# A change to a kernel

A Trainium2 kernel in raw Bass. Each change is traced through the code before it is run; then its result is given, and at the end why.

## The inputs

From the reference program:

~~~python
kernel_name = 'mk_adj_resnorm_d4_adj_r2_1c5449'
~~~

The reference program's inputs, by name, type and shape:

~~~text
x: float32 [64, 128, 256]
adj: float32 [64, 128, 128]
nodemask: bool [64, 128]
L0_gnn_W: float32 [256, 512]
L1_gnn_Wq_w: float32 [256, 256]
L1_gnn_Wq_b: float32 [256]
L1_gnn_Wk_w: float32 [256, 256]
L1_gnn_Wk_b: float32 [256]
L1_gnn_Wv_w: float32 [256, 256]
L1_gnn_Wv_b: float32 [256]
L2_gnn_W_qkv: float32 [256, 1536]
L2_gnn_W_out: float32 [512, 256]
L2_gnn_b_out: float32 [256]
L3_gnn_Wv: float32 [256, 256]
L3_gnn_bv: float32 [256]
L3_gnn_aw: float32 [512, 1]
L3_gnn_ab: float32 [1]
L3_gnn_Wk: float32 [3, 256, 256]
L3_gnn_bk: float32 [3, 256]
~~~

## The kernel

This version passes the check below. Parts that the changes do not touch are left out, as marked.

~~~python
from contextlib import ExitStack
import numpy as np
import concourse.bass as bass
from concourse import mybir
F32 = mybir.dt.float32
F32R = mybir.dt.float32r
U8 = mybir.dt.uint8
ALU = mybir.AluOpType
ACT = mybir.ActivationFunctionType
AX = mybir.AxisListType
N = 128
D = 256
# ... lines 13 to 21 left out
BANK = {
    "m0": 7, "m1": 0, "aXT": 1, "aG": 4, "aV": 5, "aS": 3, "aPV0": 0, "aPV1": 4, "x2T": 4, "k0": 2, "k1": 0, "q0": 3,
    "q1": 7, "v0": 2, "v1": 7, "Se0": 6, "So0": 5, "Se1": 3, "So1": 0, "T00": 4, "T01": 7, "T10": 2, "T11": 3, "PV0": 4,
    "PV1": 7, "out": 5, "kXT": 5, "y20": 3, "y21": 6, "y010": 6, "y011": 1, "ksj": 0, "kT": 2,
}
DONE = """Lx0T LadjT0 Lx0 LadjT1 Lmask Ladj2 Ladj3 Sy mXhi mXlo mAhi mAlo mE0 mL0 mW1 mE1 mL1 mA1 mH1 mH2 mR mN aR aE aXT aXhi aXlo aXf
aGT aVlo aS aEx aP aPhi aPlo aPV1 aH1 aN x2T hXhi hXlo x2b k0 ek0 k1 ek1 q1 eq1 v1 ev1 gM ex exs mix S0 x00 M00 T00 eT00 x01 T01
eT01 PV0 ohi0 olo0 S1 E10 T10 x11 T11 eT11 PV1 ohi1 out1 hH1 hH2 hRs hN kXT kXhi kXlo ks y20 kyhi0 kylo0 Ty0 k1hi0 k1lo0 TT0 y21
kylo1 Ty1 k1hi1 k1lo1 kdg ksj kz kE kW kNm kT kThi kTlo kH1 kH2 yN""".split()
INNER_DONE = """mDeg mRdeg mSum mBn mRv aDen aRec aRden aBn aRsv gRow gM2 hR00 hR01 hR10 hR11 hBn hRsv kSc kSp kSl kDen kSum kBn kRsv kRsr""".split()
SETUP = "ident in_m in_p in_q in_a in_h in_k weights_mm weights_ev weights_hi weights_lo weights_pool gate edge_pe edge_act edge_dve edge_pool".split()
EDGE = {
# ... lines 34 to 39 left out
    ("aRs", 1): 1, ("aRs", 2): 2, ("kRs", 31): 3, ("kRs", 32): 4,
    ("TT1", 32): 17, ("kRs", 33): 5,
}
WEIGHT = {"pRow": 1, "pA": 2, "pCol": 3, "hiM": 1, "hiV": 2, "hiW": 3, "hiP": 4, "hiQ": 5, "hiK": 6, "hiO": 7, "hiH": 8, "loM": 1, "loV": 2, "loP": 3, "loO": 4, "bk3": 5, "loQ": 1, "loK": 2, "loW": 3, "loH": 4}
LOADS = {"m": 1, "p": 3, "q": 2, "a": 2, "h": 3, "k": 2 * HOPS}
def build(nc, x, xt, adj, adjt, mask, maskT, wm, wq, wk, wvT, bv, columns, wqkv, wout, bout, wkvT, kab, wk3, bk3_rows, out):
    pairs = x.shape[0] // G
    with ExitStack() as ctx:
        def sb(name, *shape, dt=F32):
            return ctx.enter_context(nc.sbuf_tensor(name, [128, *shape], dt))
        S = {n: ctx.enter_context(nc.semaphore(n)) for n in DONE + INNER_DONE + SETUP}
# ... lines 51 to 72 left out
        x0, x1, x1b, x2, x2b, x3 = (sb(n, G, D) for n in "x0 x1 x1b x2 x2b x3".split())
# ... lines 74 to 137 left out
        def _(sp):
# ... lines 139 to 198 left out
            def last_Sy(p, g, count):
                sp.wait_ge(S["yN"], count)
                gate()
                sp.dma_start(og[p][:, g], y[:, g]).then_inc(S["Sy"], 16)
            def do_Sy(p):
                sp.wait_ge(S["yN"], p + 1)
# ... lines 205 to 220 left out
        def _(pool):
            def mark(instruction, edge):
                if edge:
                    instruction.then_inc(S["edge_pool"], 1)
# ... lines 225 to 242 left out
            def loQ():
                for c in range(C):
                    last = low(Wqkv, wqkv_in[:, c, 0], (every, c, 0), "hiQ")
                last.then_inc(S["weights_pool"], 1)
            def loK():
                for c in range(C):
                    last = low(Wqkv, wqkv_in[:, c, 1], (every, c, 1), "hiK")
                last.then_inc(S["weights_pool"], 1)
            def loW():
                for c in range(C):
                    last = low(Wqkv, wqkv_in[:, c, 2], (every, c, 2), "hiW")
                last.then_inc(S["weights_pool"], 1)
            def loH():
                for i in range(2):
                    low(Wy01, wk3_in[:, i], (every, every, slice(i * D, (i + 1) * D)), "hiH")
                low(Wy2, wk3_in[:, 2], (every, every, slice(0, D)), "hiH").then_inc(S["weights_pool"], 1)
# ... lines 259 to 269 left out
            def do_x1b(n):
                before("aH1", n)
                pool.tensor_tensor(x1b[:], x1[:], bv_bc[:].unsqueeze(1).broadcast_to([128, G, D]), ALU.add)
# ... lines 273 to 325 left out
            def last_kRs(g, count):
# ... lines 327 to 333 left out
                pool.tensor_tensor(shift["k"][:, own], shift["k"][:, own], rstd["k"][:, own], ALU.mult).then_inc(S["edge_pool"], 1)
# ... lines 335 to 337 left out
            loW(); do_aP(2); do_mix(1); pool.wait_ge(S["in_h"], 16 * LOADS["h"]); do_x2b(1); do_mR(3); do_aPlo(2); do_mXlo(4)
# ... lines 339 to 351 left out
        def _(pe):
            def mark(instruction, edge):
                if edge:
                    instruction.then_inc(S["edge_pe"], 1)
# ... lines 356 to 395 left out
            def warm(name, count):
                for _ in range(count):
                    pe.matmul(bank_of(name)[:], Wm[0][:, 0, 0:128], Wm[0][:, 0], start=True, stop=True)
# ... lines 399 to 457 left out
            def do_mW0(n, edge=False):
                pe.wait_ge(S["mXlo"], n)
                mark(mean_weights(0), edge)
# ... lines 461 to 469 left out
            def do_aXT(n):
                pe.wait_ge(S["mN"], n)
                transposes("aXT", x1).then_inc(S["aXT"], 1)
            def do_aG(n, edge=False):
                pe.wait_ge(S["aXlo"], n)
# ... lines 475 to 479 left out
            def do_aV(n, edge=False):
                for g in range(G):
                    for c in range(C):
                        mm = product3(bank_of("aV")[:, g * D:(g + 1) * D], node_part("a", c, g), part(Wv, every, c), c == 0, c == C - 1)
                mark(mm, edge)
# ... lines 485 to 490 left out
            def do_aPV0(n):
                pe.wait_ge(S["aVlo"], n)
                pe.wait_ge(S["aPlo"], n)
                product3(bank_of("aPV0")[:, 0:D + 2], part(aP, every, 0), part(av, every, 0))
            def do_aPV1(n):
                product3(bank_of("aPV1")[:, 0:D + 2], part(aP, every, 1), part(av, every, 1)).then_inc(S["aPV1"], 1)
# ... lines 497 to 510 left out
            def do_v1(n):
                heads_v(1).then_inc(S["v1"], 1)
            def do_S0(n):
                pe.wait_ge(S["ek0"], n)
                heads_scores(0).then_inc(S["S0"], 1)
# ... lines 516 to 527 left out
            def do_T10(n):
                heads_transpose(1, 0).then_inc(S["T10"], 1)
            def do_T11(n):
                heads_transpose(1, 1).then_inc(S["T11"], 1)
            def do_PV1(n):
                pe.wait_ge(S["eT11"], n)
                heads_values(1).then_inc(S["PV1"], 1)
            def do_out1(n):
                heads_out(1).then_inc(S["out1"], 1)
            def do_kXT(n, source=x3):
                pe.wait_ge(S["hN"], n)
                transposes("kXT", source).then_inc(S["kXT"], 1)
            def do_y20(n):
                hop_two(0).then_inc(S["y20"], 1)
            def do_y010(n):
                hops_zero_one(0)
            def do_Ty0(n):
                hop(0, slice(D, 2 * D), ky2).then_inc(S["Ty0"], 1)
            def do_TT0(n):
                pe.wait_ge(S["k1lo0"], n)
                hop(0, slice(0, D), ky1).then_inc(S["TT0"], 1)
            def do_y21(n):
                pe.wait_ge(S["kXlo"], n)
                hop_two(1).then_inc(S["y21"], 1)
            def do_y011(n):
                hops_zero_one(1)
            def do_Ty1(n):
                pe.wait_ge(S["kTlo"], n)
                hop(1, slice(D, 2 * D), ky2).then_inc(S["Ty1"], 1)
            def do_TT1(n):
                pe.wait_ge(S["k1lo1"], n)
                return hop(1, slice(0, D), ky1)
            def last_kT(n):
                pe.wait_ge(S["kNm"], n)
                pe.transpose(bank_of("kT")[:, N:2 * N], kt[:, 1], ident[:]).then_inc(S["kT"], 1)
                pe.wait_ge(S["kNm"], n + 1)
                pe.transpose(bank_of("PV0")[:, 0:N], kt[:, 0], ident[:]).then_inc(S["kT"], 1)
            def last_Ty0(count):
                pe.wait_ge(S["kTlo"], count)
                hop(0, slice(D, 2 * D), ky2).then_inc(S["Ty0"], 1)
            def do_ksj_plain(n):
                pe.wait_ge(S["ks"], n)
                for g in range(G):
                    mm = pe.matmul(bank_of("ksj")[:, g * N:(g + 1) * N], ks[:, g, 1:2].broadcast_to([128, 128]), ident[:], start=True, stop=True)
                mm.then_inc(S["ksj"], 1)
            def do_ksj(n):
                pe.wait_ge(S["kdg"], n)
                for t in range(2):
                    mm = pe.matmul(bank_of("ksj")[:, 0:G * N], ones_r[:], kdg[t][:].rearrange("p g n -> p (g n)"), start=t == 0, stop=t == 1)
                mm.then_inc(S["ksj"], 1)
            def do_kT(n):
                pe.wait_ge(S["kNm"], n)
                for g in range(G):
                    mm = pe.transpose(bank_of("kT")[:, g * N:(g + 1) * N], kt[:, g], ident[:])
                mm.then_inc(S["kT"], 1)
            pRow(); pe.wait_ge(S["weights_lo"], WEIGHT["loM"]); pe.wait_ge(S["mXlo"], 1); do_mW1(1)
            pe.wait_ge(S["weights_lo"], WEIGHT["loM"]); do_mW0(1, edge=True); pA(); pe.wait_ge(S["mAlo"], 1); do_mA1(1)
# ... lines 585 to 597 stand in the diff
            pe.wait_ge(S["edge_dve"], EDGE["M10", 1]); do_T10(1); pe.wait_ge(S["mH1"], 4); do_T01(1); pe.wait_ge(S["hXlo"], 2)
            do_k1(2); pe.wait_ge(S["eT01"], 1); do_q1(2); pe.wait_ge(S["aEx"], 3); pe.wait_ge(S["edge_dve"], EDGE["M11", 1])
            do_T11(1); do_T00(1); do_k0(2); do_PV0(1); do_PV1(1); do_q0(2, edge=True); do_aPV0(3)
            pe.wait_ge(S["weights_lo"], WEIGHT["loO"]); pe.wait_ge(S["olo0"], 1); do_out0(1); do_aPV1(3); do_aXT(4)
            pe.wait_ge(S["weights_lo"], WEIGHT["loO"]); pe.wait_ge(S["edge_dve"], EDGE["olo1", 1]); do_out1(1)
            pe.wait_ge(S["aH1"], 3); pe.wait_ge(S["edge_act"], EDGE["eq0", 2]); do_S1(2); pe.wait_ge(S["hH1"], 1); do_S0(2)
            do_v1(2); do_aG(4); do_kXT(1); do_mW1(5); pe.wait_ge(S["ev1"], 2); do_mW0(5, edge=True)
            pe.wait_ge(S["weights_pool"], WEIGHT["loH"]); pe.wait_ge(S["weights_lo"], WEIGHT["loP"]); do_y21(1)
            pe.wait_ge(S["weights_pool"], WEIGHT["loH"]); pe.wait_ge(S["weights_lo"], WEIGHT["loP"])
            pe.wait_ge(S["edge_dve"], EDGE["x10", 2]); do_y20(1); pe.wait_ge(S["weights_pool"], WEIGHT["loH"])
            pe.wait_ge(S["aXf"], 4); do_y011(1); do_v0(2, edge=True); do_mA1(5); do_mA0(5, edge=True)
            pe.wait_ge(S["weights_pool"], WEIGHT["loH"]); pe.wait_ge(S["ks"], 1); do_y010(1); pe.wait_ge(S["aGT"], 4); do_x2T(3)
            pe.wait_ge(S["kylo0"], 1); do_aS(4); pe.wait_ge(S["weights_hi"], WEIGHT["hiP"]); pe.wait_ge(S["mH1"], 5); do_ksj(1)
            do_aV(4); do_T01(2); pe.wait_ge(S["aEx"], 4); do_T11(2); pe.wait_ge(S["edge_dve"], EDGE["M10", 2]); do_T10(2)
            pe.wait_ge(S["kz"], 1); pe.wait_ge(S["hXlo"], 3); do_k1(3); pe.wait_ge(S["eT01"], 2); do_q1(3); do_kT(1); do_T00(2)
            pe.wait_ge(S["eT11"], 2); do_q0(3); do_Ty1(1); do_Ty0(1); do_PV0(2); do_PV1(2); do_TT1(1); do_TT0(1); do_aPV0(4)
            pe.wait_ge(S["olo0"], 2); do_out0(2); do_aPV1(4); pe.wait_ge(S["edge_dve"], EDGE["olo1", 2]); do_out1(2)
            with pe.Fori(5, pairs) as t:
                do_k0(t - 2); do_v1(t - 2); pe.wait_ge(S["hH1"], t - 3); pe.wait_ge(S["kH1"], t - 4); do_S0(t - 2); do_S1(t - 2)
                pe.wait_ge(S["ev1"], t - 2); do_mW0(t + 1); do_aXT(t); do_kXT(t - 3); do_v0(t - 2); pe.wait_ge(S["x11"], t - 2)
                do_mW1(t + 1); do_aG(t); do_mA0(t + 1); do_y21(t - 3); do_y20(t - 3); do_mA1(t + 1); pe.wait_ge(S["aXf"], t)
                do_y011(t - 3); do_aV(t); pe.wait_ge(S["aGT"], t); do_x2T(t - 1); pe.wait_ge(S["mH1"], t + 1); do_T01(t - 2)
                pe.wait_ge(S["kylo0"], t - 3); do_aS(t); pe.wait_ge(S["kylo1"], t - 3); do_y010(t - 3); do_ksj(t - 3)
                pe.wait_ge(S["eT01"], t - 2); do_q1(t - 1); pe.wait_ge(S["aEx"], t); do_T11(t - 2); do_T00(t - 2); do_T10(t - 2)
                pe.wait_ge(S["kz"], t - 3); do_k1(t - 1); do_PV0(t - 2); pe.wait_ge(S["eq1"], t - 1); do_PV1(t - 2); do_kT(t - 3)
                do_q0(t - 1); pe.wait_ge(S["ek1"], t - 1); do_aPV0(t); pe.wait_ge(S["olo0"], t - 2); do_aPV1(t); do_out0(t - 2)
                do_Ty1(t - 3); do_Ty0(t - 3); do_out1(t - 2); do_TT1(t - 3); do_TT0(t - 3)
            do_k0(30); do_v1(30); pe.wait_ge(S["kH1"], 28); do_S0(30); do_S1(30); do_aXT(32); do_kXT(29); do_v0(30); do_aG(32)
            do_y21(29); do_y20(29); pe.wait_ge(S["aXf"], 32); do_y011(29); do_aV(32); pe.wait_ge(S["aGT"], 32); do_x2T(31)
            do_T01(30); pe.wait_ge(S["kylo0"], 29); do_aS(32); pe.wait_ge(S["kylo1"], 29); do_y010(29); do_ksj(29)
            pe.wait_ge(S["eT01"], 30); do_q1(31); pe.wait_ge(S["aEx"], 32); do_T11(30); do_T00(30); do_T10(30)
            pe.wait_ge(S["kz"], 29); do_k1(31); do_PV0(30); do_PV1(30); do_kT(29); do_q0(31); pe.wait_ge(S["ek1"], 31)
            do_aPV0(32); pe.wait_ge(S["olo0"], 30); do_aPV1(32); do_out0(30); do_Ty1(29); do_Ty0(29); do_out1(30); do_TT1(29)
            do_TT0(29); do_k0(31); do_v1(31); pe.wait_ge(S["kH1"], 29); do_S0(31); do_S1(31); do_kXT(30); do_v0(31); do_y21(30)
            do_y20(30); do_y011(30); do_x2T(32); do_T01(31); pe.wait_ge(S["kylo1"], 30); do_y010(30); do_ksj(30)
            pe.wait_ge(S["eT01"], 31); do_q1(32); do_T11(31); do_T00(31); pe.wait_ge(S["edge_act"], EDGE["ev0", 31]); do_T10(31)
            pe.wait_ge(S["kz"], 30); do_k1(32); do_PV0(31); do_PV1(31); do_kT(30); do_q0(32); pe.wait_ge(S["olo0"], 31)
            do_out0(31); do_Ty1(30); do_Ty0(30); do_out1(31); do_TT1(30); do_TT0(30); do_k0(32); do_v1(32)
            pe.wait_ge(S["kH1"], 30); do_S0(32); do_S1(32); pe.wait_ge(S["x01"], 32); warm("kXT", 4); do_kXT(31); do_v0(32)
            pe.wait_ge(S["x00"], 32); warm("y21", 3); do_y21(31); do_y20(31); do_y011(31)
# ... lines 638 to 644 stand in the diff
        def _(act):
            def mark(instruction, edge):
                if edge:
                    instruction.then_inc(S["edge_act"], 1)
            def copy(dst, src):
                return act.activation(dst, src, ACT.Copy)
            def before(op, n, step=1):
                if not isinstance(n, int) or n > 1:
                    act.wait_ge(S[op], step * (n - 1))
            def hiM():
                act.wait_ge(S["in_m"], 16 * LOADS["m"])
                copy(Wm[0][:], wm_in)
                act.wait_ge(S["ident"], 3)
                copy(my[0][:, :, D:D + 2], ones[:].rearrange("p (g n) -> p g n", g=G)).then_inc(S["weights_hi"], 1)
            def hiV():
                act.wait_ge(S["in_a"], 16 * LOADS["a"])
                copy(Wv[0][:], wv_in)
                act.wait_ge(S["ident"], 3)
                copy(av[0][:, :, D:D + 2], ones[:].rearrange("p (g n) -> p g n", g=G)).then_inc(S["weights_hi"], 1)
            def hiP():
                act.wait_ge(S["weights_mm"], 3)
                copy(A[0][:], chunks(bank_A))
                copy(ones_r[:], ones[:, 0:1].broadcast_to([128, 128]))
                for i in range(2):
                    last = copy(Wy2[0][:, :, D + i], bank_cols[:, C:3 * C].rearrange("p (c v) -> p c v", c=C)[:, :, 1 - i])
                last.then_inc(S["weights_hi"], 1)
            def high_heads(i):
                act.wait_ge(S["in_h"], 16 * LOADS["h"])
                copy(Wqkv[0][:, :, i], wqkv_in[:, :, i]).then_inc(S["weights_hi"], 1)
            def hiQ():
                high_heads(0)
            def hiK():
                high_heads(1)
            def hiW():
                high_heads(2)
            def hiO():
                act.wait_ge(S["in_h"], 16 * LOADS["h"])
                act.activation(Wo[0][:], wo_in, ACT.Copy, scale=LA).then_inc(S["weights_hi"], 1)
            def hiH():
                act.wait_ge(S["in_k"], 16 * LOADS["k"])
                for i in range(2):
                    copy(Wy01[0][:, :, i * D:(i + 1) * D], wk3_in[:, i])
                copy(Wy2[0][:, :, 0:D], wk3_in[:, 2]).then_inc(S["weights_hi"], 1)
            def do_mXhi(n):
                act.wait_ge(S["Lx0T"], 16 * n)
                copy(xT["m"][0][:], x0T[:]).then_inc(S["mXhi"], 1)
            def do_mAhi(n):
                act.wait_ge(S["LadjT0"], 16 * n)
                copy(adjm[0][:], adj0T[:]).then_inc(S["mAhi"], 1)
            def do_mE0(n):
                copy(mx[:, 0], bank_of("m0")[:, 0:D])
                copy(my[0][:, 0, 0:D], bank_of("m0")[:, D:2 * D]).then_inc(S["mE0"], 1)
            def do_mE1(n):
                act.wait_ge(S["mW1"], n)
                copy(mx[:, 1], bank_of("m1")[:, 0:D])
                copy(my[0][:, 1, 0:D], bank_of("m1")[:, D:2 * D]).then_inc(S["mE1"], 1)
            def do_aE(n):
                act.wait_ge(S["aR"], n)
                act.activation(aer[:], ar[:], ACT.Exp, bias=cq_col[:, 0:1]).then_inc(S["aE"], 1)
            def do_aXhi(n):
                act.wait_ge(S["aXT"], n)
                copy(xT["a"][0][:], chunks(bank_of("aXT"))).then_inc(S["aXhi"], 1)
            def do_aXf(n):
                act.wait_ge(S["aXlo"], n)
                copy(x1T[:], chunks(bank_of("aXT"))).then_inc(S["aXf"], 1)
# ... lines 710 to 731 left out
            def do_eq1(n):
                act.wait_ge(S["q1"], n)
                act.activation(qT[:, 2:4], chunks(bank_of("q1")), ACT.Copy, scale=-(DH ** -0.5)).then_inc(S["eq1"], 1)
# ... lines 735 to 777 left out
            def do_kXhi(n):
                act.wait_ge(S["kXT"], n)
                copy(xT["k"][0][:], chunks(bank_of("kXT"))).then_inc(S["kXhi"], 1)
# ... lines 781 to 783 left out
            def do_k1hi0(n):
                act.wait_ge(S["Ty0"], n)
                copy(ky1[0][:, 0], bank_of("y010")[:, D:2 * D]).then_inc(S["k1hi0"], 1)
            def do_kyhi1(n, edge=False):
                act.wait_ge(S["y21"], n)
                mark(copy(ky2[0][:, 1], bank_of("y21")[:, 0:D]), edge)
            def do_k1hi1(n):
                act.wait_ge(S["Ty1"], n)
                copy(ky1[0][:, 1], bank_of("y011")[:, D:2 * D]).then_inc(S["k1hi1"], 1)
# ... lines 793 to 806 left out
            def do_yN(n):
                before("Sy", n, 16)
                for g in range(G):
                    last = act.activation(y[:, g], hh["k"][:, g], ACT.Identity, bias=shift["k"][:, g:g + 1], scale=rstd["k"][:, g:g + 1])
                last.then_inc(S["yN"], 1)
# ... lines 812 to 819 left out
                act.wait_ge(S["kT"], count)
                copy(kT_[0][:, g], src).then_inc(S["kThi"], 1)
            def last_yN(n, g):
                before("Sy", n, 16)
                act.activation(y[:, g], hh["k"][:, g], ACT.Identity, bias=shift["k"][:, g:g + 1], scale=rstd["k"][:, g:g + 1]).then_inc(S["yN"], 1)
            do_mXhi(1); hiM(); do_mAhi(1); act.wait_ge(S["weights_hi"], WEIGHT["hiM"]); do_mE1(1)
            act.wait_ge(S["weights_hi"], WEIGHT["hiM"]); act.wait_ge(S["edge_pe"], EDGE["mW0", 1]); do_mE0(1); hiV(); do_mXhi(2)
            act.wait_ge(S["edge_pe"], EDGE["mA0", 1]); do_mAhi(2); hiW(); hiP(); act.wait_ge(S["edge_pe"], EDGE["mW0", 2])
            do_mE0(2); do_mE1(2); do_aXhi(1); do_mXhi(3); do_aXf(1); hiQ(); act.wait_ge(S["weights_lo"], WEIGHT["loP"])
            act.wait_ge(S["edge_pe"], EDGE["aG", 1]); do_aGT(1); do_ex(1); hiK(); do_aEx(1)
            act.wait_ge(S["weights_hi"], WEIGHT["hiV"]); act.wait_ge(S["edge_pe"], EDGE["aV", 1]); do_aVhi(1, edge=True)
            do_aPhi(1); act.wait_ge(S["weights_lo"], WEIGHT["loP"]); do_aE(1); do_aXhi(2); do_mE0(3)
            act.wait_ge(S["edge_pe"], EDGE["aV", 2]); do_aVhi(2); do_aXf(2); do_ex(2); act.wait_ge(S["edge_pe"], EDGE["aG", 2])
            do_aGT(2); do_mAhi(3); do_mE1(3); do_mXhi(4); do_hXhi(1); do_aEx(2); hiO(); do_aE(2); hiH(); do_aPhi(2)
            act.wait_ge(S["weights_mm"], WEIGHT["pCol"]); do_ek0(1); act.wait_ge(S["weights_lo"], WEIGHT["loM"])
            act.wait_ge(S["edge_pe"], EDGE["q0", 1]); do_eq0(1); act.wait_ge(S["weights_mm"], WEIGHT["pCol"])
            act.wait_ge(S["k1"], 1); do_ek1(1); act.wait_ge(S["weights_lo"], WEIGHT["loM"]); do_eq1(1); do_aXhi(3); do_aXf(3)
            do_mAhi(4); act.wait_ge(S["weights_lo"], WEIGHT["loV"]); do_ev1(1); do_E01(1, edge=True)
            act.wait_ge(S["edge_dve"], EDGE["x10", 1]); do_E10(1); act.wait_ge(S["edge_pe"], EDGE["aG", 3]); do_aGT(3)
            act.wait_ge(S["edge_pe"], EDGE["mW0", 4]); do_mE0(4); do_mE1(4); act.wait_ge(S["x00"], 1); do_E00(1); do_hXhi(2)
            act.wait_ge(S["weights_lo"], WEIGHT["loV"]); do_ev0(1, edge=True); do_E11(1, edge=True)
            act.wait_ge(S["weights_pool"], WEIGHT["loW"]); act.wait_ge(S["weights_lo"], WEIGHT["loO"]); do_eT01(1)
            act.wait_ge(S["weights_pool"], WEIGHT["loW"]); act.wait_ge(S["weights_lo"], WEIGHT["loO"]); do_eT10(1); do_aEx(3)
            do_aVhi(3, edge=True); do_mXhi(5); do_aPhi(3); do_eq1(2); act.wait_ge(S["weights_pool"], WEIGHT["loW"])
            act.wait_ge(S["weights_lo"], WEIGHT["loO"]); do_eT00(1); do_ek1(2); act.wait_ge(S["weights_pool"], WEIGHT["loW"])
            act.wait_ge(S["weights_lo"], WEIGHT["loO"]); do_eT11(1); do_ohi0(1); do_ohi1(1); do_ek0(2); do_mAhi(5); do_aE(3)
            act.wait_ge(S["edge_pe"], EDGE["q0", 2]); do_eq0(2, edge=True); do_aXhi(4); do_ev1(2); do_E01(2); do_kXhi(1)
            do_aXf(4); do_mE1(5); do_E11(2); act.wait_ge(S["edge_pe"], EDGE["mW0", 5]); do_mE0(5); do_kyhi0(1)
            do_kyhi1(1, edge=True); do_E10(2); do_aGT(4); do_E00(2); act.wait_ge(S["edge_pe"], EDGE["v0", 2]); do_ev0(2)
            do_hXhi(3); do_aEx(4); do_kz(1); do_eT01(2); do_aVhi(4, edge=True); do_eT10(2); do_kNm(1); do_eT11(2); do_kThi(1)
            do_eq1(3); do_eT00(2); do_aPhi(4); do_mAhi(6); do_ek1(3); do_k1hi1(1); do_k1hi0(1); do_ohi0(2); do_ohi1(2); do_mXhi(6)
            do_aE(4); do_eq0(3); do_ex(3); do_ek0(3); do_ev1(3); do_E01(3); do_aXhi(5); do_mE0(6); do_kXhi(2); do_aXf(5)
            do_E11(3); do_mE1(6); act.wait_ge(S["x00"], 3); do_E00(3); do_kyhi1(2); do_aGT(5); do_kyhi0(2); do_E10(3); do_hXhi(4)
            do_eT01(3); do_ev0(3); do_aEx(5); do_mXhi(7); do_aVhi(5); do_kz(2); act.wait_ge(S["T11"], 3); do_eT11(3); do_eT00(3)
            do_eT10(3); do_eq1(4); do_aPhi(5); do_kNm(2); act.wait_ge(S["k1"], 4); do_ek1(4); do_ohi0(3); do_yN(1); do_ohi1(3)
            do_kThi(2); do_aE(5); do_k1hi1(2); do_k1hi0(2); do_eq0(4); do_mAhi(7)
            with act.Fori(7, pairs) as t:
                do_ek0(t - 3); do_ev1(t - 3); do_ex(t - 3); do_E01(t - 3); do_aXhi(t - 1); do_mE0(t); do_kXhi(t - 4)
                do_E11(t - 3); do_mE1(t); do_aXf(t - 1); do_E10(t - 3); do_kyhi1(t - 4); do_kyhi0(t - 4); do_aGT(t - 1)
                do_E00(t - 3); do_hXhi(t - 2); do_eT01(t - 3); do_ev0(t - 3); do_mXhi(t + 1); do_aEx(t - 1); do_aVhi(t - 1)
                do_kz(t - 4); do_eq1(t - 2); do_eT00(t - 3); do_eT10(t - 3); do_eT11(t - 3); do_kNm(t - 4); do_aPhi(t - 1)
                do_aE(t - 1); do_ohi0(t - 3); do_ek1(t - 2); do_ohi1(t - 3); do_kThi(t - 4); do_yN(t - 5); do_mAhi(t + 1)
                do_k1hi1(t - 4); do_k1hi0(t - 4); do_eq0(t - 2)
            do_ek0(29); do_ev1(29); do_ex(29); do_E01(29); do_aXhi(31); do_mE0(32); do_kXhi(28); do_E11(29); do_mE1(32)
            do_aXf(31); do_E10(29); do_kyhi1(28); do_kyhi0(28); do_aGT(31); do_E00(29); do_hXhi(30); do_eT01(29); do_ev0(29)
            do_aEx(31); do_aVhi(31); do_kz(28); do_eq1(30); do_eT00(29); do_eT10(29); do_eT11(29); do_kNm(28); do_aPhi(31)
            do_aE(31); do_ohi0(29); do_ek1(30); do_ohi1(29); do_kThi(28); do_yN(27); do_k1hi1(28); do_k1hi0(28); do_eq0(30)
            do_ek0(30); do_ev1(30); do_ex(30); do_E01(30); do_aXhi(32); do_kXhi(29); do_E11(30, edge=True); do_aXf(32); do_E10(30)
            do_kyhi1(29); do_kyhi0(29); do_aGT(32); do_E00(30); do_hXhi(31); do_eT01(30); do_ev0(30); do_aEx(32); do_aVhi(32)
            do_kz(29); do_eq1(31); do_eT00(30); do_eT10(30); do_eT11(30); do_kNm(29); do_aPhi(32); do_aE(32); do_ohi0(30)
            do_ek1(31); do_ohi1(30); do_kThi(29); do_yN(28); do_k1hi1(29); do_k1hi0(29); do_eq0(31); do_ek0(31); do_ev1(31)
            do_ex(31); do_E01(31); do_kXhi(30); do_E11(31, edge=True); act.wait_ge(S["edge_dve"], EDGE["x10", 31]); do_E10(31)
            do_kyhi1(30); do_kyhi0(30); do_E00(31); do_hXhi(32); do_eT01(31); do_ev0(31, edge=True); do_kz(30); do_eq1(32)
            do_eT00(31); do_eT10(31); do_eT11(31); do_kNm(30); do_ohi0(31); do_ek1(32); do_ohi1(31); do_kThi(30); do_yN(29)
            do_k1hi1(30); do_k1hi0(30); do_eq0(32); do_ek0(32); do_ev1(32); do_ex(32); do_E01(32); do_kXhi(31)
            do_E11(32, edge=True); act.wait_ge(S["edge_dve"], EDGE["x10", 32]); do_E10(32); do_kyhi1(31); do_kyhi0(31)
            do_E00(32, edge=True); do_eT01(32); do_ev0(32, edge=True); do_kz(31); do_eT00(32); do_eT10(32); do_eT11(32)
# ... lines 877 to 883 stand in the diff
            def mark(instruction, edge):
                if edge:
                    instruction.then_inc(S["edge_dve"], 1)
            def gate():
                dve.sem_inc(S["gate"], 1)
            def before(op, n, step=1):
                if not isinstance(n, int) or n > 1:
                    dve.wait_ge(S[op], step * (n - 1))
            def low(pair, src, index, after):
                dve.wait_ge(S["weights_hi"], WEIGHT[after])
                return dve.tensor_tensor(pair[1][index], src, as_f32(pair[0][index]), ALU.subtract)
            def loM():
                low(Wm, wm_in, every, "hiM")
                low(my, ones[:].rearrange("p (g n) -> p g n", g=G), (every, every, slice(D, D + 2)), "hiM").then_inc(S["weights_lo"], 1)
            def loV():
                low(Wv, wv_in, every, "hiV")
                low(av, ones[:].rearrange("p (g n) -> p g n", g=G), (every, every, slice(D, D + 2)), "hiV").then_inc(S["weights_lo"], 1)
            def loP():
                dve.wait_ge(S["weights_hi"], WEIGHT["hiP"])
                dve.wait_ge(S["weights_mm"], 3)
                dve.tensor_copy(u_col[:], bank_cols[:, 0:C])
                dve.tensor_copy(cq_col[:], bank_cols[:, 3 * C:3 * C + 1])
                dve.wait_ge(S["in_q"], 16 * LOADS["q"])
                dve.tensor_scalar(ke2[:, 0:1], bank_cols[:, 3 * C + 1:3 * C + 2], kab_col[:, 0:1], None, ALU.add)
                dve.memset(ke2[:, 1:2], 0.0)
                dve.tensor_copy(wrow_bc[:], bank_rows[:, 0:D])
                for i in range(2):
                    low(Wy2, bank_cols[:, C:3 * C].rearrange("p (c v) -> p c v", c=C)[:, :, 1 - i], (every, every, D + i), "hiP")
                low(A, chunks(bank_A), every, "hiP").then_inc(S["weights_lo"], 1)
            def loO():
                dve.wait_ge(S["weights_hi"], WEIGHT["hiO"])
                dve.scalar_tensor_tensor(out=Wo[1][:], in0=wo_in, scalar=LA, in1=as_f32(Wo[0][:]), op0=ALU.mult,
                                         op1=ALU.subtract).then_inc(S["weights_lo"], 1)
            def bk3():
                dve.wait_ge(S["in_k"], 16 * LOADS["k"])
                dve.tensor_tensor(bk3_bc[:], bk3_in[:, 0], bk3_in[:, 1], ALU.add).then_inc(S["weights_ev"], 1)
                dve.wait_ge(S["weights_ev"], 1)
                dve.tensor_tensor(bk3_bc[:], bk3_bc[:], bk3_in[:, 2], ALU.add).then_inc(S["weights_lo"], 1)
            def do_mL0(n):
                dve.wait_ge(S["mE0"], n)
                dve.tensor_tensor(my[1][:, 0, 0:D], bank_of("m0")[:, D:2 * D], as_f32(my[0][:, 0, 0:D]), ALU.subtract).then_inc(S["mL0"], 1)
            def do_mL1(n):
                dve.wait_ge(S["mE1"], n)
                dve.tensor_tensor(my[1][:, 1, 0:D], bank_of("m1")[:, D:2 * D], as_f32(my[0][:, 1, 0:D]), ALU.subtract).then_inc(S["mL1"], 1)
            def do_mH1(n):
                dve.wait_ge(S["mA1"], n)
                for g in range(G):
                    last = dve.tensor_scalar(degmax[:, g:g + 1], bank_of(f"m{g}")[:, D:D + 1], EPS_DEG, None, ALU.max)
                last.then_inc(S["mDeg"], 1)
                dve.wait_ge(S["mDeg"], n)
                dve.reciprocal(rdeg[:], degmax[:]).then_inc(S["mRdeg"], 1)
                dve.wait_ge(S["mRdeg"], n)
                for g in range(G):
                    last = dve.scalar_tensor_tensor(out=msum[:, g], in0=bank_of(f"m{g}")[:, 0:D], scalar=rdeg[:, g:g + 1],
                                                    in1=mx[:, g], op0=ALU.mult, op1=ALU.add)
                last.then_inc(S["mH1"], 1)
            def do_mH2(n):
                dve.wait_ge(S["mH1"], n)
# ... lines 942 to 954 left out
            def do_mN(n):
                dve.wait_ge(S["mR"], n)
                before("aR", n)
                for g in range(G):
                    last = dve.tensor_scalar(x1[:, g], hh["m"][:, g], mv["m"][:, g, 0:1], rstd["m"][:, g:g + 1], ALU.subtract, ALU.mult)
                last.then_inc(S["mN"], 1)
            def do_aR(n):
                for g in range(G):
                    last = dve.tensor_tensor_reduce(aprod[:, g], x1[:, g], wrow_bc[:], 1.0, 0.0, ALU.mult, ALU.add, ar[:, g:g + 1])
                last.then_inc(S["aR"], 1)
            def do_aXlo(n):
                dve.wait_ge(S["aXhi"], n)
                dve.tensor_tensor(xT["a"][1][:], chunks(bank_of("aXT")), as_f32(xT["a"][0][:]), ALU.subtract).then_inc(S["aXlo"], 1)
# ... lines 968 to 1070 left out
            def do_hH1(n):
                dve.wait_ge(S["out1"], n)
                dve.tensor_tensor(hh["h"][:], bank_of("out")[:].rearrange("p (g n) -> p g n", g=G), x2b[:], ALU.add).then_inc(S["hH1"], 1)
            def do_hH2(n):
                dve.wait_ge(S["hH1"], n)
# ... lines 1076 to 1094 left out
            def do_kXlo(n):
                dve.wait_ge(S["kXhi"], n)
                dve.tensor_tensor(xT["k"][1][:], chunks(bank_of("kXT")), as_f32(xT["k"][0][:]), ALU.subtract).then_inc(S["kXlo"], 1)
# ... lines 1098 to 1109 left out
            def do_kylo1(n):
                dve.tensor_tensor(ky2[1][:, 1], bank_of("y21")[:, 0:D], as_f32(ky2[0][:, 1]), ALU.subtract).then_inc(S["kylo1"], 1)
# ... lines 1112 to 1128 left out
            def do_kH1(n):
                dve.wait_ge(S["TT0"], n)
                for g in range(G):
                    last = dve.tensor_tensor(ksum[:, g], bank_of(f"y01{g}")[:, 0:D], bk3_bc[:], ALU.add)
                last.then_inc(S["kH1"], 1)
            def do_kH2(n):
                dve.wait_ge(S["kH1"], n)
# ... lines 1136 to 1146 left out
                last.then_inc(S["kH2"], 1)
            def last_kW(n, g, count):
                dve.wait_ge(S["kz"], count)
                dve.tensor_tensor(kz[:, g], kl[:, g], kl5[:, g], ALU.max).then_inc(S["kE"], 1)
                dve.wait_ge(S["Ladj3"], 16 * n)
                dve.wait_ge(S["kE"], count)
                dve.tensor_tensor_reduce(kw[:, g], kz[:, g], adj3[:, g], 1.0, EPS_ROW, ALU.mult, ALU.add, kden[:, g:g + 1]).then_inc(S["kDen"], 1)
                dve.wait_ge(S["kDen"], count)
                dve.reciprocal(krden[:, g:g + 1], kden[:, g:g + 1]).then_inc(S["kW"], 1)
            def last_kTlo(g, count, src):
                dve.wait_ge(S["kThi"], count)
                dve.tensor_tensor(kT_[1][:, g], src, as_f32(kT_[0][:, g]), ALU.subtract).then_inc(S["kTlo"], 1)
            def last_kH(g, count):
                dve.tensor_tensor(ksum[:, g], bank_of(f"y01{g}")[:, 0:D], bk3_bc[:], ALU.add).then_inc(S["kH1"], 1)
                dve.wait_ge(S["kH1"], count)
                dve.scalar_tensor_tensor(out=hh["k"][:, g], in0=ksum[:, g], scalar=0.0, in1=x1[:, g], op0=ALU.max, op1=ALU.add).then_inc(S["kSum"], 1)
                dve.wait_ge(S["kSum"], count)
                dve.bn_stats(stats["k"][:, g], hh["k"][:, g]).then_inc(S["kBn"], 1)
                dve.wait_ge(S["kBn"], count)
                gate()
                dve.bn_aggr(mv["k"][:, g], stats["k"][:, g]).then_inc(S["kH2"], 1)
            loM(); do_mL1(1); do_mL0(1); dve.wait_ge(S["edge_pe"], EDGE["mA0", 1]); do_mH1(1); do_mH2(1); do_mN(1); loV(); loP()
            do_mL0(2); do_mL1(2); do_aXlo(1); dve.wait_ge(S["edge_pe"], EDGE["mA0", 2]); do_mH1(2); do_mH2(2)
            dve.wait_ge(S["weights_lo"], WEIGHT["loP"]); do_aR(1); do_mN(2); dve.wait_ge(S["edge_act"], EDGE["aVhi", 1])
            do_aVlo(1); do_aXlo(2); do_aH1(1); do_mL0(3); do_aH2(1, edge=True); do_aR(2)
            dve.wait_ge(S["edge_pool"], EDGE["aRs", 1]); do_aN(1); do_mL1(3); do_aVlo(2); do_hXlo(1)
            dve.wait_ge(S["edge_pe"], EDGE["mA0", 3]); do_mH1(3); do_mH2(3); loO(); do_mN(3); do_aH1(2); do_aXlo(3)
            dve.wait_ge(S["weights_pool"], WEIGHT["loW"]); do_x01(1); do_aH2(2, edge=True)
            dve.wait_ge(S["weights_pool"], WEIGHT["loW"]); dve.wait_ge(S["S1"], 1); do_x10(1, edge=True)
            dve.wait_ge(S["weights_pool"], WEIGHT["loW"]); do_x11(1); dve.wait_ge(S["weights_pool"], WEIGHT["loW"]); do_x00(1)
            dve.wait_ge(S["edge_act"], EDGE["E01", 1]); do_M01(1); dve.wait_ge(S["edge_pool"], EDGE["aRs", 2]); do_aN(2)
            do_mL0(4); do_mL1(4); do_M10(1, edge=True); do_mH1(4); do_hXlo(2); do_M00(1)
            dve.wait_ge(S["edge_act"], EDGE["E11", 1]); do_M11(1, edge=True); do_mH2(4); do_aR(3)
            dve.wait_ge(S["edge_act"], EDGE["aVhi", 3]); do_aVlo(3); do_olo0(1); bk3(); do_mN(4); do_olo1(1, edge=True); do_aH1(3)
            do_aXlo(4); do_hH1(1); do_hH2(1); dve.wait_ge(S["gM"], 2); do_x11(2); do_x01(2); do_hN(1); do_x00(2)
            do_aH2(3, edge=True); do_kXlo(1); do_x10(2, edge=True); do_mL1(5); do_M01(2); do_aN(3); do_mL0(5)
            dve.wait_ge(S["edge_act"], EDGE["kyhi1", 1]); do_kylo1(1); dve.wait_ge(S["weights_lo"], WEIGHT["loP"]); do_ks(1)
            do_M11(2); do_kylo0(1); dve.wait_ge(S["edge_pe"], EDGE["mA0", 5]); do_mH1(5); do_M10(2, edge=True); do_hXlo(3)
            do_kE(1); do_kW(1); do_M00(2); dve.wait_ge(S["edge_act"], EDGE["aVhi", 4]); do_aVlo(4); do_kTlo(1); do_mH2(5)
            do_aR(4); do_k1lo1(1); do_k1lo0(1); do_olo0(2); dve.wait_ge(S["weights_lo"], WEIGHT["bk3"]); do_kH1(1)
            do_olo1(2, edge=True); do_kH2(1); do_aH1(4); do_hH1(2); do_aH2(4); do_hH2(2); do_mN(5)
            with dve.Fori(5, pairs) as t:
                do_x01(t - 2); do_hN(t - 3); do_x11(t - 2); do_x10(t - 2); do_aXlo(t); do_x00(t - 2); do_mL0(t + 1)
                do_kXlo(t - 3); do_M01(t - 2); do_mL1(t + 1); do_M11(t - 2); do_aN(t - 1); do_mH1(t + 1); do_ks(t - 3)
                do_kylo0(t - 3); do_kylo1(t - 3); do_M10(t - 2); do_hXlo(t - 1); do_M00(t - 2); do_mH2(t + 1); do_kE(t - 3)
                do_kW(t - 3); do_aR(t); do_aVlo(t); do_mN(t + 1); do_olo0(t - 2); do_olo1(t - 2); do_kTlo(t - 3); do_aH1(t)
                do_k1lo1(t - 3); do_k1lo0(t - 3); do_aH2(t); do_hH1(t - 2); do_kH1(t - 3); do_hH2(t - 2); do_kH2(t - 3)
            do_x01(30); do_hN(29); do_x11(30); do_x10(30); do_aXlo(32); do_x00(30); do_kXlo(29); do_M01(30)
            dve.wait_ge(S["edge_act"], EDGE["E11", 30]); do_M11(30); do_aN(31); do_ks(29); do_kylo0(29); do_kylo1(29); do_M10(30)
            do_hXlo(31); do_M00(30); do_kE(29); do_kW(29); do_aR(32); do_aVlo(32); do_olo0(30); do_olo1(30); do_kTlo(29)
            do_aH1(32); do_k1lo1(29); do_k1lo0(29); do_aH2(32); do_hH1(30); do_kH1(29); do_hH2(30); do_kH2(29); do_x01(31)
            do_hN(30); do_x11(31); do_x10(31, edge=True); do_x00(31); do_kXlo(30); do_M01(31)
            dve.wait_ge(S["edge_act"], EDGE["E11", 31]); do_M11(31); do_aN(32); do_ks(30); do_kylo0(30); do_kylo1(30); do_M10(31)
            do_hXlo(32); do_M00(31); do_kE(30); do_kW(30); do_olo0(31); do_olo1(31); do_kTlo(30); do_k1lo1(30); do_k1lo0(30)
            do_hH1(31); do_kH1(30); do_hH2(31); do_kH2(30); do_x01(32); do_hN(31); do_x11(32); do_x10(32, edge=True); do_x00(32)
            do_kXlo(31); do_M01(32, edge=True); dve.wait_ge(S["edge_act"], EDGE["E11", 32]); do_M11(32); do_ks(31); do_kylo0(31)
            do_kylo1(31); do_M10(32); dve.wait_ge(S["edge_act"], EDGE["E00", 32]); do_M00(32); do_kE(31); do_kW(31); do_olo0(32)
# ... lines 1204 to 1210 stand in the diff
    import concourse.bacc as bacc
    from concourse.bass_utils import run_bass_kernel_spmd
    a = {n: np.asarray(v) for n, v in inputs.items()}
    a["nodemask"] = a["nodemask"].view(np.uint8)
    a["nodemask_T"] = a["nodemask"].T
    aw = a["L3_gnn_aw"][:, 0]
    vectors = (a["L1_gnn_Wq_b"], a["L1_gnn_Wk_b"], a["L3_gnn_bv"], aw[:D], aw[D:])
    a["columns"] = np.stack([v.reshape(C, 128) for v in vectors]).transpose(2, 0, 1)
    x, adj = a["x"], a["adj"]
    pairs = x.shape[0] // G
    a["x_T"] = x.reshape(pairs, G, N, C, 128).transpose(0, 4, 3, 1, 2).reshape(pairs, 128, C * G * N)
    a["adj_rows"] = adj.reshape(pairs, G, N, N).transpose(0, 2, 1, 3).reshape(pairs, N, G * N)
    a["adj_T"] = adj.reshape(pairs, G, N, N).transpose(0, 3, 1, 2).reshape(pairs, N, G * N)
    w = a["L0_gnn_W"]
    a["L0_gnn_W"] = np.concatenate([w[:, :D].T, w[:, D:].T], axis=1)
    a["L1_gnn_Wv_w"] = a["L1_gnn_Wv_w"].T
    a["L3_gnn_Wv"] = a["L3_gnn_Wv"].T
    a["L2_gnn_W_qkv"] = a["L2_gnn_W_qkv"].reshape(D, HEADS, 3, DH).transpose(0, 2, 1, 3).reshape(D, 3 * INNER)
    nc = bacc.Bacc("TRN2", target_bir_lowering=False, num_devices=1)
    arrays, args = {}, []
    for n in ARGS:
        arrays[f"in_{n}"] = np.ascontiguousarray(a[n])
        args.append(nc.dram_tensor(f"in_{n}", a[n].shape, mybir.dt.from_np(a[n].dtype), kind="ExternalInput").ap())
    out = nc.dram_tensor("out_0", a["x"].shape, F32, kind="ExternalOutput").ap()
    build(nc, *args, out)
    return run_bass_kernel_spmd(nc, [arrays], core_ids=[0]).results[0]["out_0"]
~~~

## The check

Each version is built for the chip and then run in the instruction-level simulator with its race detector on. The run must end, and the outputs must be finite and agree with the reference within bounds. A version can fail by a data race, a semaphore race, a deadlock, NaN or inf, wrong values, a read of memory that it has not written, or a refusal by the build. The simulator fills memory that was never written with NaN and refuses most reads of bytes that still belong to an earlier tile.

## Change 1, to the kernel above

~~~diff
--- before.py
+++ after.py
@@ -585,13 +585,13 @@
             do_mA0(1, edge=True); pCol(); pe.wait_ge(S["mH1"], 1); do_mW0(2, edge=True); do_mW1(2); pe.wait_ge(S["ident"], 3)
             do_aXT(1); do_mA1(2); do_mA0(2, edge=True); pe.wait_ge(S["weights_lo"], WEIGHT["loP"]); do_aG(1, edge=True)
             pe.wait_ge(S["aGT"], 1); do_aS(1); pe.wait_ge(S["weights_lo"], WEIGHT["loV"]); do_aV(1, edge=True)
-            pe.wait_ge(S["mH1"], 2); do_mW0(3); do_aXT(2); do_aPV0(1); do_aPV1(1); pe.wait_ge(S["aXlo"], 2); do_aV(2, edge=True)
+            pe.wait_ge(S["mH1"], 2); do_mW0(3); warm("aXT", 5); do_aXT(2); do_aPV0(1); do_aPV1(1); pe.wait_ge(S["aXlo"], 2); do_aV(2, edge=True)
             pe.wait_ge(S["aH1"], 1); do_aG(2, edge=True); do_mW1(3); pe.wait_ge(S["aGT"], 2); do_x2T(1); do_aS(2)
             pe.wait_ge(S["mAlo"], 3); do_mA1(3); do_mA0(3, edge=True); pe.wait_ge(S["weights_pool"], WEIGHT["loK"])
             pe.wait_ge(S["hXlo"], 1); do_k0(1); pe.wait_ge(S["weights_pool"], WEIGHT["loQ"]); pe.wait_ge(S["aEx"], 2)
             do_q0(1, edge=True); pe.wait_ge(S["weights_pool"], WEIGHT["loK"]); pe.wait_ge(S["mH1"], 3); do_k1(1)
             pe.wait_ge(S["weights_pool"], WEIGHT["loQ"]); do_q1(1); pe.wait_ge(S["ek1"], 1); warm("aPV0", 5); do_aPV0(2)
-            do_aPV1(2); do_aXT(3); pe.wait_ge(S["eq1"], 1); do_S0(1); pe.wait_ge(S["weights_pool"], WEIGHT["loW"]); do_v1(1)
+            do_aPV1(2); warm("aXT", 3); do_aXT(3); pe.wait_ge(S["eq1"], 1); do_S0(1); pe.wait_ge(S["weights_pool"], WEIGHT["loW"]); do_v1(1)
             pe.wait_ge(S["aH1"], 2); do_S1(1); do_aG(3, edge=True); pe.wait_ge(S["ev1"], 1); do_mW0(4, edge=True)
             pe.wait_ge(S["x11"], 1); do_mW1(4); pe.wait_ge(S["weights_pool"], WEIGHT["loW"]); do_v0(1); pe.wait_ge(S["aGT"], 3)
             do_x2T(2); do_mA0(4); do_mA1(4); do_aV(3); do_aS(3); pe.wait_ge(S["edge_act"], EDGE["ev0", 1])
@@ -638,7 +638,7 @@
             pe.wait_ge(S["edge_dve"], EDGE["M01", 32]); do_T01(32); pe.wait_ge(S["kylo1"], 31); do_y010(31); do_ksj(31)
             do_T11(32); do_T00(32); pe.wait_ge(S["edge_act"], EDGE["ev0", 32]); do_T10(32); do_PV0(32); do_PV1(32); do_kT(31)
             pe.wait_ge(S["olo0"], 32); do_out0(32); pe.wait_ge(S["edge_dve"], EDGE["olo1", 32]); do_out1(32); do_Ty1(31); do_Ty0(31); do_TT1(31); do_TT0(31)
-            pe.wait_ge(S["hH1"], 32); warm("kXT", 12); do_kXT(32, x1); pe.wait_ge(S["kH1"], 31); warm("y21", 5); do_y21(32); do_y20(32); do_y011(32)
+            pe.wait_ge(S["hH1"], 32); warm("kXT", 3); do_kXT(32, x1); pe.wait_ge(S["kH1"], 31); warm("y21", 5); do_y21(32); do_y20(32); do_y011(32)
             do_ksj_plain(32); pe.wait_ge(S["kylo1"], 32); do_y010(32); warm("kT", 4); last_kT(32); do_Ty1(32); last_Ty0(33); do_TT1(32).then_inc(S["edge_pe"], 1)
             do_TT0(32)
         @block.scalar
@@ -877,7 +877,7 @@
             do_kNm(31); do_ohi0(32); do_ohi1(32); do_kThi(31); do_yN(30); do_k1hi1(31); do_k1hi0(31); do_kXhi(32); do_kyhi1(32)
             do_kyhi0(32); last_kz(32, 1); last_kz(32, 0); last_kNm(1, 32); last_kNm(0, 33)
             last_kThi(1, 32, bank_of("kT")[:, N:2 * N]); last_kThi(0, 33, bank_of("PV0")[:, 0:N])
-            act.wait_ge(S["edge_pool"], EDGE["kRs", 31]); do_yN(31); do_k1hi1(32); do_k1hi0(32)
+            do_k1hi1(32); do_k1hi0(32); act.wait_ge(S["edge_pool"], EDGE["kRs", 31]); do_yN(31)
             act.wait_ge(S["edge_pool"], EDGE["kRs", 32]); last_yN(32, 1); act.wait_ge(S["edge_pool"], EDGE["kRs", 33]); last_yN(32, 0)
         @block.vector
         def _(dve):
@@ -1204,7 +1204,7 @@
             do_olo1(32, edge=True); do_kTlo(31); do_hH1(32); do_hH2(32); do_k1lo1(31); do_k1lo0(31)
             last_hN(32, x1); do_kH1(31); do_kXlo(32); do_kH2(31); do_ks(32); do_kylo0(32); do_kylo1(32); last_kW(32, 1, 32); last_kW(32, 0, 33)
             last_kTlo(1, 32, bank_of("kT")[:, N:2 * N]); last_kTlo(0, 33, bank_of("PV0")[:, 0:N]); do_k1lo1(32); do_k1lo0(32)
-            dve.wait_ge(S["edge_pe"], EDGE["TT1", 32]); last_kH(1, 32); dve.wait_ge(S["TT0"], 32); last_kH(0, 33)
+            dve.wait_ge(S["yN"], 31); dve.wait_ge(S["edge_pe"], EDGE["TT1", 32]); last_kH(1, 32); dve.wait_ge(S["TT0"], 32); last_kH(0, 33)
 ARGS = ["x", "x_T", "adj_rows", "adj_T", "nodemask", "nodemask_T", "L0_gnn_W", "L1_gnn_Wq_w", "L1_gnn_Wk_w", "L1_gnn_Wv_w", "L1_gnn_Wv_b",
         "columns", "L2_gnn_W_qkv", "L2_gnn_W_out", "L2_gnn_b_out", "L3_gnn_Wv", "L3_gnn_ab", "L3_gnn_Wk", "L3_gnn_bk"]
 def kernel(**inputs):
~~~

### Trace

1. The diff, hunk by hunk.
 - PE prologue: `warm("aXT", 5)` before `do_aXT(2)`, writing PSUM bank 1 and reading `Wm[0]`.
 - PE prologue: `warm("aXT", 3)` before `do_aXT(3)`, same bank.
 - PE tail: `warm("kXT", 12)` becomes 3, bank 5.
 - ACT tail: `do_k1hi1(32); do_k1hi0(32)` move ahead of the `edge_pool` wait (3) and `do_yN(31)`. These touch `ky1[0]`, banks 1 and 6, `hh["k"]`, `shift`, `rstd`, `y`.
 - DVE tail: `dve.wait_ge(S["yN"], 31)` before `last_kH(1, 32)`.

2. First warm. Each matmul writes all of bank 1, with no wait of its own. `BANK` gives bank 1 to `aXT` and `y011` only, and `y011` is first written much later. Are the readers of `aXT(1)` finished? They are `aXhi(1)`, `aXf(1)` on ACT and `aXlo(1)` on DVE. PE has already run `do_aG(1)`, which holds `pe.wait_ge(S["aXlo"], n)` with n=1; `aXlo(1)` itself waited on `aXhi` at 1. For `aXf(1)`, PE passed `pe.wait_ge(S["aGT"], 1)` before `do_aS(1)`, and ACT issues `do_aXf(1)` before `do_aGT(1)`. The Trainium skill (TensorE) calls ACT's queue strict FIFO, and `aGT`'s increment comes from the later engine instruction. All three reads lie before the warm.

3. Could a setup bank (`bank_cols`, `bank_rows`, `bank_A`, whose lines are left out) be bank 1? PE waited on `weights_lo` at `loP` before `do_aG(1)`, and `loP` follows `hiP` and the DVE reads of those banks, so even that case is ordered.

4. Operands: `Wm[0][:, 0, 0:128]` is 128 columns and the moving `Wm[0][:, 0]` is at most one bank wide, as in the existing warms. `hiM` wrote it before `do_mW1(1)` could use it. `start=True, stop=True` leaves no open group, and no partial sum lives in bank 1. `do_aXT(2)` waits on `mN` at 2 and follows on the same PE queue; the readers of bank 1 wait for `aXT` at 2, raised by the transposes. Warm data is overwritten before any reader.

5. Second warm. Readers of pair 2: PE waited on `aXlo` at 2 before `do_aV(2)`, and on `aGT` at 2 before `do_x2T(1)`. ACT's order is `do_aXf(2); do_ex(2); ...; do_aGT(2)`. Both sit ahead of the new warm, so nothing in bank 1 is still being read.

6. `warm("kXT", 3)`: the wait `hH1` at 32 and the transposes stay. Fewer dummy matmuls remove no semaphore and no needed data; only time changes.

7. ACT move, overwriting of `hh["k"]`. Formerly `yN(31)` preceded `k1hi1(32)`, and the chain `k1hi1` → `k1lo1` → `TT1` ordered `last_kH(1, 32)` after it. That chain no longer covers `yN(31)`. Does DVE overwrite `hh["k"][:, 1]` too early? The new `dve.wait_ge(S["yN"], 31)` precedes both `last_kH` calls; `do_yN(31)` increments once after its two reads, bringing `yN` to 31, and `last_yN` brings 32 and 33 later. Closed for g=1 and g=0.

8. `shift` and `rstd` are also read by `yN(31)`. Pool rewrites them in `last_kRs`, whose wait lines are partly left out. Its pair 32 input is `mv["k"]`, produced under `kH2`, which DVE raises only after the new wait. The same chain keeps `edge_pool` from reaching 4 before ACT's wait for 3 is met and `yN(31)` done.

9. Deadlock? `yN(31)` needs `edge_pool` at 3, from `kRs` 31, fed by `do_kH2(31)`, earlier on DVE; and `Sy` at 480, from store 30. ACT first needs `Ty1` at 32 and `Ty0` at 32, which follow `kTlo` at 32 and 33; both `last_kTlo` calls precede the new wait. `k1lo1(32)` and `k1lo0(32)` also precede it and need only the moved `k1hi` pair. No edge returns to an instruction behind the wait.

10. `k1hi1(32)` and `k1hi0(32)` write `ky1[0]`, last read by `TT1(31)` and `TT0(31)`, which PE issued before `Ty1(32)` and `Ty0(32)`; the waits on those cover it. They read banks 1 and 6 before `TT1(32)`/`TT0(32)`, held by `k1lo1` and `k1lo0`. `y` keeps its order: `yN(31)` after store 30, `last_yN` after store 31.

11. The riskiest new access is the late `yN(31)` read of `hh["k"]` against `last_kH`; `dve.wait_ge(S["yN"], 31)` closes it. The bank 1 warms are closed by the `aXlo` and `aGT` waits. The forecast is a pass, with residual doubt in the omitted Pool lines.

Verdict before the run: it passes the check (chance of passing: 92 in 100).

### Result

The version passed the check.

## Why change 1 passed

A near version failed with a data race:

~~~text
RaceCondition: Single-core race (core 0)
WRITE(h_k) without proper synchronization with prior op READ(h_k) which is Activation instruction #1870, but this WRITE is only synchronized with Activation instructions through #1868.
Prior Instruction I-3279 : ACT Activation out=[dt.float32@y_set+256:[[512, 128], [1, 256]]] in=[dt.float32@h_k_set+256:[[512, 128], [1, 256]], dt.float32@shift_k_set+1:[[2, 128], [1, 1]], dt.float32@rstd_k_set+1:[[2, 128], [1, 1]], 0] func=ActivationFunctionType.Identity  update:S[yN]++1
[cut]
~~~

From that version to this one:

~~~diff
--- before.py
+++ after.py
@@ -1205,5 +1205,5 @@
             last_hN(32, x1); do_kH1(31); do_kXlo(32); do_kH2(31); do_ks(32); do_kylo0(32); do_kylo1(32); last_kW(32, 1, 32); last_kW(32, 0, 33)
             last_kTlo(1, 32, bank_of("kT")[:, N:2 * N]); last_kTlo(0, 33, bank_of("PV0")[:, 0:N]); do_k1lo1(32); do_k1lo0(32)
-            dve.wait_ge(S["edge_pe"], EDGE["TT1", 32]); last_kH(1, 32); dve.wait_ge(S["TT0"], 32); last_kH(0, 33)
+            dve.wait_ge(S["yN"], 31); dve.wait_ge(S["edge_pe"], EDGE["TT1", 32]); last_kH(1, 32); dve.wait_ge(S["TT0"], 32); last_kH(0, 33)
 ARGS = ["x", "x_T", "adj_rows", "adj_T", "nodemask", "nodemask_T", "L0_gnn_W", "L1_gnn_Wq_w", "L1_gnn_Wk_w", "L1_gnn_Wv_w", "L1_gnn_Wv_b",
         "columns", "L2_gnn_W_qkv", "L2_gnn_W_out", "L2_gnn_b_out", "L3_gnn_Wv", "L3_gnn_ab", "L3_gnn_Wk", "L3_gnn_bk"]
~~~

The risky access is the late read in `do_yN(31)`. With `do_k1hi1(32); do_k1hi0(32)` placed ahead of it on ACT, the path `k1hi1` to `k1lo1` to `edge_pe` at `EDGE["TT1", 32]`, with `do_k1lo0(32)` for the second copy, proves only that ACT has finished those two copies. It says nothing of the two later activations that read `hh["k"]`. `last_kH` then overwrites `hh["k"][:, g]` with its `scalar_tensor_tensor`.

The near version lacks only `dve.wait_ge(S["yN"], 31)`. Its message names a WRITE of h_k against the ACT read #1870, which carries `update:S[yN]++1`, while the write is ordered only through #1868. That read covers `h_k_set+256`, the g=1 half, so the write is likely that of `last_kH(1, 32)`; #1868 is likely the copy of `do_k1hi0(32)`. In the passing kernel `do_yN(31)` stood before `do_k1hi1(32)`, so the same path covered it.

The added wait is met only by the increment on the second activation of `do_yN(31)`, and both `last_kH` calls follow it. It makes no cycle: `do_k1lo1(32); do_k1lo0(32)` and `do_kH2(31)` stand before it on DVE.

The deciding rule, from the code and the message: with no barrier between, an overwrite by another engine needs a wait that reaches the last reader, not merely an earlier instruction of the reader's engine.

The trace in hindsight. Step 7 decided it: it saw that the chain "no longer covers `yN(31)`" and that the new wait precedes both `last_kH` calls. The near version's message confirms the first half. Recounted: `Sy` at 16 × 30 = 480, `edge_pool` at 3, `kTlo` at 32 and 33, `yN` at 31 then 32 and 33, bank 1 held by `aXT` and `y011`. Step 8 rested partly on the left-out lines of `last_kRs`, and steps 2 and 5 on the left-out body of `do_aGT`; the pass settles those doubts for the simulator only. No chip run is shown.

To carry over. When a reader is moved behind instructions of its own engine whose completion used to order a later overwrite, check whether the overwriting engine still waits, directly or through other engines, on an increment of that reader or of a later compute instruction or drain of its engine. If a wait is added, check that everything the reader depends on comes before it.
